# A change to a kernel

A Trainium2 kernel in raw Bass. Each change is traced through the code before it is run; then its result is given, and at the end why.

## The inputs

From the reference program:

~~~python
kernel_name = 'mk_decoder_preln_d4_seqx_r4_55d34e'
~~~

The reference program's inputs, by name, type and shape:

~~~text
x: float32 [8, 100, 256]
ctx_1024: float32 [8, 361, 256]
ctxb_2048x8: float32 [8, 361, 8]
mask_Bx1x1xS2_if1: int32 [8, 1, 1, 361]
mask_BxSxS2_bk0: bool [8, 100, 361]
L0_attn_w_q: float32 [16, 64, 256]
L0_attn_w_k: float32 [16, 64, 256]
L0_attn_w_v: float32 [16, 64, 256]
L0_attn_w_o: float32 [1024, 256]
L0_xattn_Wq: float32 [256, 256]
L0_xattn_bq: float32 [256]
L0_xattn_Wk: float32 [256, 256]
L0_xattn_bk: float32 [256]
L0_xattn_Wv: float32 [256, 256]
L0_xattn_bv: float32 [256]
L0_xattn_Wo: float32 [256, 256]
L0_xattn_bo: float32 [256]
L0_ffn_Ws1: float32 [256, 128]
L0_ffn_Ws2: float32 [128, 256]
L0_ffn_W1: float32 [8, 256, 128]
L0_ffn_W2: float32 [8, 128, 256]
L0_ffn_Wr: float32 [256, 8]
L1_attn_Wq: float32 [256, 256]
L1_attn_bq: float32 [256]
L1_attn_Wk: float32 [256, 256]
L1_attn_bk: float32 [256]
L1_attn_Wv: float32 [256, 256]
L1_attn_bv: float32 [256]
L1_attn_Wo: float32 [256, 256]
L1_attn_bo: float32 [256]
L1_xattn_Wq: float32 [256, 256]
L1_xattn_bq: float32 [256]
L1_xattn_Wk: float32 [256, 256]
L1_xattn_bk: float32 [256]
L1_xattn_Wv: float32 [256, 256]
L1_xattn_bv: float32 [256]
L1_xattn_Wo: float32 [256, 256]
L1_xattn_bo: float32 [256]
L1_ffn_gate_w: float32 [256, 8]
L1_ffn_gate_b: float32 [8]
L1_ffn_w1: float32 [8, 256, 1024]
L1_ffn_b1: float32 [8, 1024]
L1_ffn_w2: float32 [8, 1024, 256]
L1_ffn_b2: float32 [8, 256]
L1_ffn_ws1: float32 [256, 1024]
L1_ffn_bs1: float32 [1024]
L1_ffn_ws2: float32 [1024, 256]
L1_ffn_bs2: float32 [256]
L2_attn_delta: float32 [256, 2, 1]
L2_attn_alpha: float32 [256, 2, 1]
L2_attn_beta: float32 [256, 2, 1]
L2_attn_gamma: float32 [256, 2]
L2_attn_omega: float32 [256]
L2_xattn_Wq: float32 [256, 256]
L2_xattn_Wkv: float32 [512, 256]
L2_xattn_Wout: float32 [256, 256]
L2_ffn_Wr: float32 [8, 256]
L2_ffn_W1: float32 [8, 256, 1024]
L2_ffn_W2: float32 [8, 1024, 256]
L3_attn_q_c: float32 [64, 256]
L3_attn_beta: float32 [16]
L3_attn_Wq: float32 [256, 256]
L3_attn_bq: float32 [256]
L3_attn_Wk: float32 [256, 256]
L3_attn_bk: float32 [256]
L3_attn_Wv: float32 [256, 256]
L3_attn_bv: float32 [256]
L3_attn_Wo: float32 [256, 256]
L3_attn_bo: float32 [256]
L3_xattn_Wq: float32 [256, 256]
L3_xattn_Wk: float32 [256, 256]
L3_xattn_Wv: float32 [256, 256]
L3_xattn_Wo: float32 [256, 256]
L3_xattn_bo: float32 [256]
L3_ffn_Wg: float32 [256, 256]
L3_ffn_bg: float32 [256]
L3_ffn_We: float32 [8, 256, 256]
L3_ffn_be: float32 [8, 256]
~~~

## The kernel

This version passes the check below. Parts that the changes do not touch are left out, as marked.

~~~python
from contextlib import ExitStack
import numpy as np
import concourse.bass as bass
from concourse import mybir
B, S, E = 8, 100, 256
P = 128
KC = E // P
SKV = 361
CH = 121
NCH = 3
PADKV = CH * NCH
LAST = SKV - CH * (NCH - 1)
EPS = 1e-5
# ... lines 14 to 19 left out
I32 = mybir.dt.int32
# ... lines 21 to 25 left out
        self.nc, self.ctx, self.dram = nc, ctx, dram
        self.x = ctx.enter_context(nc.sbuf_tensor("x", [S, B, E], F32))
        self.ident = ctx.enter_context(nc.sbuf_tensor("ident", [P, P], F32))
        self.stats = ctx.enter_context(nc.sbuf_tensor("stats", [S, B, 6], F32))
        self.moments = ctx.enter_context(nc.sbuf_tensor("moments", [S, B, 2], F32))
        self.std = ctx.enter_context(nc.sbuf_tensor("std", [S, B, 1], F32))
        self.rstd = ctx.enter_context(nc.sbuf_tensor("rstd", [S, B, 1], F32))
        self.wide = ctx.enter_context(nc.psum_tensor("wide", [P, 4, 512], F32))
        self.turned = ctx.enter_context(nc.psum_tensor("turned", [P, 2, 512], F32))
        self.summed = ctx.enter_context(nc.psum_tensor("summed", [P, 2, 512], F32))
        self.tiles = None
        self.sems = []
    def sem(self, name):
        self.sems.append(self.nc.alloc_semaphore(name=name))
# ... lines 40 to 49 left out
def load_weights(sp, net, pairs, loaded):
    for tile, source in pairs:
        sp.dma_start(tile, source).then_inc(loaded, 16)
    return 16 * len(pairs)
# ... lines 54 to 64 left out
def norm_stats_scalar(act, net, var_ready, std_ready):
    act.wait_ge(var_ready, 1)
    act.activation(net.std[:], net.std[:], ACT.Sqrt).then_inc(std_ready, 1)
def normalise(dve, net, out, b):
    return dve.tensor_scalar(out, net.x[:, b, :], net.moments[:, b, 0:1], net.rstd[:, b, :],
                             ALU.subtract, ALU.mult)
def keep_busy(pe, net, count):
    for _ in range(count):
        pe.matmul(net.summed[:, 1, 0:P], net.ident[:], net.ident[:], start=True, stop=True)
# ... lines 74 to 79 left out
class Context:
    def __init__(self, net, ctx, name):
        self.tile = ctx.enter_context(net.nc.sbuf_tensor(name, [P, B, KC, SKV], F32))
        self.parts = ((0, 2), (2, 5), (5, B))
        self.loaded = [net.nc.alloc_semaphore(name=f"{name}_loaded{n}") for n in range(len(self.parts))]
    def load(self, sp, net, which=(0, 1, 2)):
# ... lines 86 to 89 left out
        for (b0, _), loaded in zip(self.parts, self.loaded):
            if b0 == b:
                engine.wait_ge(loaded, 16)
class RowTiles:
    def __init__(self, net, ctx, name):
        self.kt = ctx.enter_context(net.nc.sbuf_tensor(name + "_kt", [P, 2, B, KC, PADKV], F32))
        self.q4 = ctx.enter_context(net.nc.sbuf_tensor(name + "_q4", [P, 2, B, KC, S], F32))
class Ahead:
    KEYS = [("k", b, m) for b in range(B) for m in range(KC)]
    V_PARTS = ((0, 2), (2, NCH))
    def __init__(self, net, ctx):
        self.net = net
        self.kt = ctx.enter_context(net.nc.sbuf_tensor("ahead_kt", [P, B, KC, SKV], F32))
        self.v = ctx.enter_context(net.nc.sbuf_tensor("ahead_v", [CH, B, NCH, E], F32))
        self.wk = ctx.enter_context(net.nc.sbuf_tensor("ahead_wk", [P, KC, E], F32))
        self.wv = ctx.enter_context(net.nc.sbuf_tensor("ahead_wv", [P, KC, E], F32))
# ... lines 106 to 111 left out
    def project(self, pe, what, u):
        kind, b, i = what
        bank, ctxt = self.bank(u), self.net.context.tile
# ... lines 115 to 118 left out
        for c in range(*self.V_PARTS[i]):
            at = (c - self.V_PARTS[i][0]) * E
# ... lines 121 to 124 left out
    def copy(self, act, what, u):
        kind, b, i = what
        bank = self.bank(u)
# ... lines 128 to 136 left out
class Soon:
    KEYS = [(b, m) for b in range(B) for m in range(KC)]
# ... lines 139 to 144 stand in the diff
        self.net = net
        self.wk, self.wv = sb("wk", [P, KC, E]), sb("wv", [P, KC, E])
        self.bk, self.bv = sb("bk", [P, KC]), sb("bv", [P, E])
        self.energy, self.gates = sb("energy", [CH, B * NCH, 8]), sb("gates", [CH, B * NCH])
        self.kd = sb("kd", [P, self.SLOTS, KC, PADKV])
# ... lines 150 to 155 stand in the diff
        sp.dma_start(self.bk[:], dram["l1x_bk"]).then_inc(self.keys_loaded, 16)
        sp.dma_start(self.wv[:], dram["l1x_wv"]).then_inc(self.values_loaded, 16)
# ... lines 158 to 172 left out
def l0_attn(net):
    nc, dram = net.nc, net.dram
    H, D = 16, 64
    HD = H * D
    MC = HD // P
    PAIRS = B // 2
    OCTETS = 2 * B
    PS = 2 * S
    J = MC // 2
    HALF = HD // 2
# ... lines 183 to 186 left out
        pair, at = divmod(o, 4)
# ... lines 188 to 206 left out
    RING = 3
    with ExitStack() as ctx:
        def sb(name, shape, dt=F32):
            return ctx.enter_context(nc.sbuf_tensor("l0a_" + name, shape, dt))
        wq, wk, wv = (sb(n, [P, KC, HD]) for n in ("wq", "wk", "wv"))
        wo = sb("wo", [P, MC, E])
        causal = sb("causal", [S, S])
        xn = sb("xn", [S, 2, 2, E])
        xt = sb("xt", [P, 2, KC, PS])
        qt, kt = sb("qt", [P, 2, MC, PS]), sb("kt", [P, 2, MC, PS])
# ... lines 217 to 223 left out
        sem = {n: net.sem("l0a_" + n) for n in (
            "x0_loaded", "x1_loaded", "ident_loaded", "qk0_loaded", "qk1_loaded", "causal_loaded", "wv_loaded", "wo_loaded",
            "var_ready", "std_ready", "xn_ready", "unit_psum", "unit0_free", "unit1_free", "unit2_free",
            "s_psum", "s_taken", "s_ready", "e_ready", "p_ready", "pt_psum", "pt_ready", "y_psum", "y_ready")}
        unit_free = [sem[f"unit{i}_free"] for i in range(RING)]
# ... lines 229 to 238 left out
                sp.dma_start(net.ident[:], dram["ident"]).then_inc(sem["ident_loaded"], 16)
# ... lines 240 to 259 left out
                        pe.wait_ge(sem["xn_ready"], n + 1)
# ... lines 261 to 370 left out
                    act.wait_ge(sem["var_ready"], n + 1)
                    act.activation(net.std[:, b0:b1], net.std[:, b0:b1], ACT.Sqrt).then_inc(sem["std_ready"], 1)
# ... lines 373 to 398 left out
                pool.wait_ge(sem["xn_ready"], 1)
# ... lines 400 to 417 left out
                def normal(pair):
                    if pair >= 2:
                        wait_written(dve, ("xt", pair - 2, 0))
                    for a in range(2):
                        last = normalise(dve, net, xn[:, pair % 2, a, :], 2 * pair + a)
                    last.then_inc(sem["xn_ready"], 1)
                def moments(b0, b1):
                    for b in range(b0, b1):
                        dve.bn_stats(net.stats[:, b, :], net.x[:, b, :])
                    dve.drain()
                    for b in range(b0, b1):
                        dve.bn_aggr(net.moments[:, b, :], net.stats[:, b, :])
                    dve.drain()
                    dve.tensor_scalar(net.std[:, b0:b1], net.moments[:, b0:b1, 1:2], EPS, None, ALU.add).then_inc(sem["var_ready"], 1)
                def invert(b0, b1, ready):
                    dve.wait_ge(sem["std_ready"], ready)
# ... lines 434 to 459 left out
def cross_attn16(net, name, rope=False, biases=False, key_mask=False, fresh=False, spread=False):
    nc, dram = net.nc, net.dram
    H, D, V, Q = 16, 16, 32, 4
    W = D + 1
    NQ = H // Q
    QUADS = B * NQ
    SCALE = D ** -0.5
    R = 32
    MASKED = -2.0 ** 100
    TURN = (2, 3, 0, 1)
    LOW = 400
    HALF = B // 2
    COLS = HALF * S
    GROUPS = tuple((b, b + 2) for b in range(0, B, 2)) if spread else ((0, 2), (2, 4), (4, B))
    ctxt = None if fresh else net.context.tile
    kt, q4 = net.tiles.kt, net.tiles.q4
# ... lines 476 to 488 stand in the diff
        if rope:
            cos, sin = sb("cos", [P, SKV]), sb("sin", [P, SKV])
        bo = sb("bo", [S, E]) if name + "_bo" in dram else None
        if key_mask:
            maskrow = sb("maskrow", [B, KC, PADKV])
# ... lines 494 to 500 stand in the diff
        pt = pt[0:CH, 0:2 * Q * NCH * S].rearrange("p (h c s) -> p h c s", h=2 * Q, c=NCH)
        q2 = sb("q2", [P, 2, S])
        v1 = net.soon.v1 if spread else net.given.v1 if fresh else sb("v1", [CH, B, NCH, H * W + V - W])
# ... lines 504 to 508 left out
        sem = {n: net.sem(name + "_" + n) for n in (
            "wk_loaded", "wv_loaded", "wq_loaded", "wo_loaded", "rope_loaded", "words_loaded", "row_loaded",
            "var_ready", "std_ready", "ones_ready", "q4_clear", "kt_clear", "mask_ready", "mask_stored", "valid_ready",
            "unit_psum", "unit0_free", "unit1_free", "unit2_free", "unit3_free", "xn_ready", "xt_ready", "some_ready", "moved", "rotated",
            "v_psum", "v_ready", "k_ready", "q_ready", "kt0_spread", "kt1_spread", "kt2_spread", "q0_spread", "q1_spread",
            "kt0_pool", "kt1_pool", "kt2_pool", "q0_pool", "q1_pool", "mask_spread",
            "s_psum", "m_ready", "mt_psum", "q2_ready", "t_even", "t_odd", "p_ready", "w_psum", "sums_ready",
            "back_psum", "y_ready", "yt_psum", "yt_ready", "out_psum", "out_done")}
        unit_free = [sem[f"unit{i}_free"] for i in range(4)]
        kt_spread = net.soon.kt_spread if spread else [sem[f"kt{i}_spread"] for i in range(len(GROUPS))]
        q_spread = [sem[f"q{i}_spread"] for i in range(2)]
# ... lines 520 to 523 left out
        wide = net.wide
        scored = (net.turned[:, 0, :], net.turned[:, 1, :], net.summed[:, 0, :], net.summed[:, 1, :])
        v_bank = (net.turned, net.summed)
        SPREAD = 16 * (P // D) // (1 if fresh else 2)
# ... lines 528 to 539 left out
        def freed(bank):
            return sum(u % 4 == bank for u in range(UNITS))
# ... lines 542 to 554 left out
        with nc.Block() as block:
            @block.sync
            def _(sp):
                if not fresh:
                    load_weights(sp, net, [(wk[:], dram[name + "_wk"])] + ([(bk[:], dram[name + "_bk"])] if biases else []), sem["wk_loaded"])
                if rope:
                    load_weights(sp, net, [(cos[:], dram["rope_cos"]), (sin[:], dram["rope_sin"])], sem["rope_loaded"])
                if not fresh:
                    load_weights(sp, net, [(wv[:], dram[name + "_wv"])] + ([(bv[:], dram[name + "_bv"] if rope else dram[name + "_bv"].partition_broadcast(P))] if biases else []),
# ... lines 564 to 570 stand in the diff
                if key_mask:
                    sp.wait_ge(sem["mask_ready"], 1)
                    sp.dma_start(dram_mask, maskrow[:]).then_inc(sem["mask_stored"], 16)
                    sp.wait_ge(sem["mask_stored"], 16)
                    for jj in range(2):
                        sp.dma_start(kt[W::R, jj], dram_mask.partition_broadcast(Q)).then_inc(sem["mask_spread"], 16)
                def spread_queries(half):
                    if fresh and half == 0:
                        sp.wait_ge(sem["q4_clear"], 1)
                    sp.wait_ge(sem["q_ready"], KC * (half + 1))
                    for j in range(0, P // D, 1 if fresh else 2):
                        to = R * (j % Q) + 1
                        sp.dma_start(q4[to:to + D, j // Q, half * HALF:(half + 1) * HALF], qt[j * D:(j + 1) * D, half * HALF:(half + 1) * HALF]).then_inc(q_spread[half], 16)
                def spread_keys(group):
                    b0, b1 = GROUPS[group]
                    if fresh:
                        sp.wait_ge(sem["kt_clear"], b1 // 2)
                    else:
                        sp.wait_ge(sem["kt_clear"], 1)
                        sp.wait_ge(sem["k_ready"], KC * b1)
                    for j in range(0, P // D, 1 if fresh else 2):
                        to = R * (j % Q) + 1
# ... lines 593 to 607 stand in the diff
                    bank = wide[:, u % 4, :]
# ... lines 609 to 614 left out
                        pe.wait_ge(sem["valid_ready"], 1)
                        last = pe.matmul(bank[:, 0:B * NCH], ones[:], valid[:], start=True, stop=True)
                    elif kind == "x":
                        pe.wait_ge(sem["xn_ready"], 2 * b + 2)
# ... lines 619 to 627 left out
                def values(b):
                    if b >= 2:
                        pe.wait_ge(v_free, b - 1)
                    for c in range(NCH):
                        bank = v_bank[c // 2][0:rows_of(c), b % 2, (c % 2) * E:(c % 2 + 1) * E]
# ... lines 633 to 635 left out
                def score(n, pair):
                    b, g = n // NQ, n % NQ
                    if pair == 0 and g == 0:
                        for group, (b0, _) in enumerate(GROUPS):
                            if b == b0:
# ... lines 641 to 647 stand in the diff
                    if n >= 1:
                        pe.wait_ge(sem["m_ready"], 2 * (n - 1) + pair + 1)
                    for i in (2 * pair, 2 * pair + 1):
                        pe.matmul(wide[0:S, i, 0:SKV], q4[R * i:R * (i + 1), g % 2, b, g // 2, :], kt[R * i:R * (i + 1), g % 2, b, g // 2, 0:SKV],
# ... lines 652 to 677 left out
                    last.then_inc(sem["w_psum"], 1)
# ... lines 679 to 701 left out
                def project_context():
                    pe.wait_ge(sem["wk_loaded"], 32 if biases else 16)
                    for t in range(B):
# ... lines 705 to 718 left out
                        if t in (2, 3):
                            if t == 2:
# ... lines 721 to 737 stand in the diff
                    pe.wait_ge(sem["row_loaded"], 16)
                score(0, 0)
                score(0, 1)
                if not fresh:
# ... lines 742 to 745 left out
                pe.wait_ge(sem["ones_ready"], 1)
# ... lines 747 to 759 left out
                for b in range(B + 2):
# ... lines 761 to 764 left out
                    if b >= 2:
# ... lines 766 to 773 stand in the diff
                    u = unit["k", b, m]
                    act.wait_ge(sem["unit_psum"], u + 1)
                    if biases:
                        act.activation(kd[:, b, m, 0:SKV], wide[:, u % 4, 0:SKV], ACT.Identity, bias=bk[:, m:m + 1]).then_inc(unit_free[u % 4], 1)
                    else:
                        act.activation(kd[:, b, m, 0:SKV], wide[:, u % 4, 0:SKV], ACT.Copy).then_inc(unit_free[u % 4], 1)
# ... lines 780 to 791 left out
                for t in range(B):
                    if rope and t == 1:
                        values(0)
                    if not rope and not fresh:
                        for m in range(KC):
                            keys(t, m)
# ... lines 798 to 804 stand in the diff
                def exps(n, turns):
                    for j in turns:
                        h = Q * n + j
                        act.wait_ge(t_psum[j % 2], h // 2 + 1)
                        if n >= 2:
                            act.wait_ge(sem["w_psum"], n - 1)
                        act.activation(pt[:, h % 8], scored[j][0:CH, 0:NCH * S].rearrange("s (c t) -> s c t", c=NCH), ACT.Exp).then_inc(sem["p_ready"], 1)
# ... lines 812 to 822 left out
                    act.wait_ge(sem["w_psum"], n + 1)
# ... lines 824 to 837 left out
            def _(pool):
                def spare_values():
                    pool.memset(v1[:, :, :, H * W:], 0.0)
                    pool.memset(v1[:, :, :, 0:H * W].rearrange("s b c (h w) -> s b c h w", w=W)[:, :, :, :, D:W], 1.0).then_inc(sem["ones_ready"], 1)
# ... lines 842 to 850 left out
                if fresh:
# ... lines 852 to 858 stand in the diff
                if fresh and not spread:
                    for pair in range(1, B // 2):
                        pool.memset(kt[:, :, 2 * pair:2 * pair + 2], -1.0)
# ... lines 862 to 877 left out
                    pool.drain().then_inc(sem["q_ready"], KC)
                def spread_queries(half):
                    pool.wait_ge(sem["q_ready"], KC * (half + 1))
                    for j in range(1, P // D, 2):
                        to = R * (j % Q) + 1
                        pool.dma_start(q4[to:to + D, j // Q, half * HALF:(half + 1) * HALF], qt[j * D:(j + 1) * D, half * HALF:(half + 1) * HALF]).then_inc(q_pool[half], 16)
                def spread_keys(group):
                    b0, b1 = GROUPS[group]
                    pool.wait_ge(sem["k_ready"], KC * b1)
                    for j in range(1, P // D, 2):
                        to = R * (j % Q) + 1
# ... lines 889 to 906 left out
            def _(dve):
                def rotate(kind, b):
                    n = place_of[kind, b]
                    if n >= 2:
                        dve.wait_ge(sem["rotated"], n - 1)
                    for m in range(KC):
                        u = unit[kind, b, m]
                        dve.wait_ge(sem["unit_psum"], u + 1)
                        if kind == "k":
                            got, shift, at = wide[:, u % 4, 0:SKV], bk[:, m:m + 1], slice(0, SKV)
                            by_cos, by_sin = cos[:], sin[:]
                            to_cos, to_sin = with_cos[:, n % 2, m, 0:SKV], with_sin[:, n % 2, m, 0:SKV]
                        else:
                            got, shift, at = wide[:, u % 4, 0:COLS].rearrange("p (b s) -> p b s", b=HALF), bq[:, m:m + 1], slice(0, COLS)
                            by_cos, by_sin = (t[:, 0:S].unsqueeze(1).broadcast_to([P, HALF, S]) for t in (cos, sin))
                            to_cos, to_sin = (t[:, n % 2, m].rearrange("p (b s) -> p b s", b=HALF) for t in (with_cos, with_sin))
                        dve.scalar_tensor_tensor(out=to_sin, in0=got, scalar=shift, in1=by_sin, op0=ALU.add, op1=ALU.mult)
# ... lines 924 to 953 stand in the diff
                    for c in range(NCH):
                        last = dve.tensor_copy(values_of(b, c), values_psum(b, c))
                    last.then_inc(v_free, 1)
                def queries(half, m):
                    u = unit["q", half, m]
                    got = wide[:, u % 4, 0:COLS].rearrange("p (b s) -> p b s", b=HALF)
                    dve.wait_ge(sem["unit_psum"], u + 1)
                    dst = qt[:, half * HALF:(half + 1) * HALF, m, :]
                    if biases:
                        dve.tensor_scalar(dst, got, bq[:, m:m + 1], SCALE, ALU.add, ALU.mult).then_inc(unit_free[u % 4], 1)
                    else:
                        dve.tensor_scalar(dst, got, SCALE, None, ALU.mult).then_inc(unit_free[u % 4], 1)
                    dve.drain().then_inc(sem["q_ready"], 1)
                for t in range(B):
# ... lines 968 to 974 left out
                    if key_mask and t == 1:
                        u = unit["some", 0, 0]
                        dve.wait_ge(sem["unit_psum"], u + 1)
# ... lines 978 to 984 stand in the diff
                            for m in range(KC):
                                queries(t - 2, m)
                def highest(n, pair):
                    dve.wait_ge(sem["s_psum"], Q * n + 2 * pair + 2)
                    dve.tensor_reduce(mx[:, n % 2, :].rearrange("s (i r) -> s i r", r=R)[:, 2 * pair:2 * pair + 2, 0:1],
                                      wide[0:S, 2 * pair:2 * pair + 2, 0:SKV], X_AX, ALU.max).then_inc(sem["m_ready"], 1)
# ... lines 991 to 1040 left out
    nc, dram = net.nc, net.dram
    D = 64
    SCALE = D ** -0.5
    HALF = B // 2
# ... lines 1045 to 1053 left out
        def sb(n, shape, dt=F32):
            return ctx.enter_context(nc.sbuf_tensor("l2x_" + n, shape, dt))
        wq, wo = (sb(n, [P, KC, E]) for n in ("wq", "wo"))
        words = sb("words", [S, B, dram["query_mask"].shape[-1]], I32)
        bias = sb("bias", [S, B, SKV])
        xn = sb("xn", [S, B, E])
        xt, qt = sb("xt", [P, KC, B, S]), sb("qt", [P, KC, B, S])
# ... lines 1061 to 1066 left out
        sem = {n: net.sem("l2x_" + n) for n in (
            "wq_loaded", "wo_loaded", "words_loaded", "var_ready", "std_ready", "cleared", "xn_ready",
            "unit_psum", "unit0_free", "unit1_free", "unit2_free", "unit3_free", "s_psum", "m_ready", "e_ready", "p_ready", "t_psum", "pt_ready",
            "y_psum", "yt_ready", "out_psum", "out_done")}
        unit_free = [sem[f"unit{i}_free"] for i in range(RING)]
# ... lines 1072 to 1097 left out
                        pe.wait_ge(sem["xn_ready"], 2 * b + 2)
# ... lines 1099 to 1143 left out
                pe.wait_ge(sem["wq_loaded"], 16)
# ... lines 1145 to 1162 left out
                norm_stats_scalar(act, net, sem["var_ready"], sem["std_ready"])
# ... lines 1164 to 1209 left out
                norm_stats_vector(dve, net, sem["var_ready"], sem["std_ready"])
                for b in range(B):
                    normalise(dve, net, xn[:, b, :], b).then_inc(sem["xn_ready"], 1)
# ... lines 1213 to 1235 left out
                dve.wait_ge(sem["words_loaded"], 16)
# ... lines 1237 to 1250 left out
def top_two_vector(dve, net, t, gap_ready, exp_ready, both=None, both_ready=None):
# ... lines 1252 to 1286 left out
    nc, dram = net.nc, net.dram
# ... lines 1288 to 1290 left out
    HALF = B * S // 2
    HALF_B = B // 2
    with ExitStack() as ctx:
        def sb(n, shape, dt=F32):
            return ctx.enter_context(nc.sbuf_tensor("l0f_" + n, shape, dt))
# ... lines 1296 to 1302 left out
        xn = sb("xn", [S, 2, E])
# ... lines 1304 to 1308 left out
        sem = {n: net.sem("l0f_" + n) for n in (
            "loaded", "w0", "w1", "w2", "var_ready", "std_ready", "xn_ready", "xt_psum", "xt_ready", "l_psum",
            "l_taken", "gap_ready", "exp_ready", "h_psum", "h_ready", "y_psum", "y_added")}
# ... lines 1312 to 1417 left out
def l1_attn(net):
    nc, dram = net.nc, net.dram
    H, D, V, Q, R = 16, 16, 32, 4, 32
    W = D + 1
    NQ = H // Q
    HALF = B // 2
    SQ = 3
    KT = P // D
    soon = net.soon
# ... lines 1427 to 1432 stand in the diff
        wqk, wv, wo = sb("wqk", [P, KC, 2 * E]), sb("wv", [P, KC, E]), sb("wo", [P, KC, E])
        bqk, bv, bo = sb("bqk", [S, 2 * E]), sb("bv", [S, E]), sb("bo", [S, E])
        headmask = sb("headmask", [P, 2])
        pairs = [(wqk[:], dram["l1a_wqk"]), (wv[:], dram["l1a_wv"]), (wo[:], dram["l1a_wo"]), (headmask[:], dram["headmask2"]),
# ... lines 1437 to 1439 left out
        xn = sb("xn", [S, 2, E])
        scratch = sb("scratch", [P, 2 * Q * NQ * S])
        xt = scratch[:, 0:KC * B * S].rearrange("p (k b s) -> p k b s", k=KC, b=B)
        sq = scratch[0:S, KC * B * S:KC * B * S + SQ * 2 * E].rearrange("s (n e) -> s n e", n=SQ)
        num, den = (scratch[0:S, i * Q * NQ * S:(i + 1) * Q * NQ * S].rearrange("s (i j t) -> s i j t", i=Q, j=NQ) for i in range(2))
        qk = sb("qk", [S, B, 2 * E])
        unit = sb("unit", [S, 2 * E])
        norm = sb("norm", [S, B, 2 * H])
# ... lines 1448 to 1454 stand in the diff
        y = sb("y", [S, 2, H, D])
        yt = sb("yt", [P, 2, KC, S])
        sem = {n: net.sem("l1a_" + n) for n in (
# ... lines 1458 to 1463 stand in the diff
            return (h % 8) // 2, 2 * (h // 8) + h % 2
        def heads(b):
            return v1[:, b, 0:H * W].rearrange("s (h w) -> s h w", w=W)
        def key_bank(u):
            return wide[:, u % 4, 0:SKV] if u < AHEAD else summed[:, 0, 0:SKV]
        with nc.Block() as block:
            @block.sync
            def _(sp):
# ... lines 1472 to 1482 stand in the diff
                    b, m = soon.KEYS[u]
# ... lines 1484 to 1568 left out
                def project(b):
                    pe.wait_ge(sem["yt_ready"], b + 1)
# ... lines 1571 to 1576 stand in the diff
                for b in range(B):
                    turn_x(b)
# ... lines 1579 to 1584 left out
                    if b >= B - 2:
                        turn_qk(b - B + 2)
# ... lines 1587 to 1599 stand in the diff
                    if 1 <= n <= B:
                        project_values(n - 1, 0)
# ... lines 1602 to 1604 left out
                        turn_qk(n + 2)
                    if 1 <= n <= B:
# ... lines 1607 to 1612 stand in the diff
                    b, m = soon.KEYS[u]
                    act.wait_ge(sem["k_psum"], u + 1)
                    if u >= AHEAD and u % (2 * KC) == 0:
                        act.wait_ge(soon.kt_spread[b // 2 - 2], 16 * KT)
                    act.activation(soon.kd[:, b % soon.SLOTS, m, 0:SKV], key_bank(u), ACT.Identity, bias=soon.bk[:, m:m + 1]).then_inc(sem["k_taken"], 1)
# ... lines 1618 to 1670 left out
                act.preload_act_table_set("natural_log_exp_and_others")
# ... lines 1672 to 1682 stand in the diff
            @block.gpsimd
            def _(pool):
                def mask(b):
                    pool.wait_ge(sem["qkt_ready"], b + 1)
                    if b >= 2:
                        pool.wait_ge(sem["cos_psum"], Q * (b - 1))
                    for m in range(KC):
                        last = pool.tensor_tensor(qm[:, b % 2, m], qkt[:, b % 2, m, :].unsqueeze(1).broadcast_to([P, 2, S]),
                                                  headmask[:].unsqueeze(2).broadcast_to([P, 2, S]), ALU.mult)
                    last.then_inc(sem["qm_ready"], 1)
                def gate(b):
                    for i, (c0, c1) in enumerate(soon.V_PARTS):
                        pool.wait_ge(sem["v_taken"], 2 * b + i + 1)
                        for c in range(c0, c1):
                            rows = soon.rows_of(c)
                            pool.tensor_tensor(soon.heads(b, c), soon.heads(b, c),
                                               soon.gates[0:rows, b * NCH + c:b * NCH + c + 1].unsqueeze(2).broadcast_to([rows, H, D]), ALU.mult)
# ... lines 1700 to 1718 stand in the diff
            def _(dve):
                norm_stats_vector(dve, net, sem["var_ready"], sem["std_ready"])
                for b in range(B):
                    if b >= 2:
                        dve.wait_ge(sem["xt_psum"], b - 1)
                    normalise(dve, net, xn[:, b % 2, :], b).then_inc(sem["xn_ready"], 1)
# ... lines 1725 to 1792 left out
                dve.wait_ge(sem["gate_exp"], 1)
# ... lines 1794 to 1807 stand in the diff
                        weights(n, 0)
# ... lines 1809 to 1812 left out
                    if 1 <= n <= B:
# ... lines 1814 to 1819 stand in the diff
    nc, dram = net.nc, net.dram
# ... lines 1821 to 1823 left out
    NT = (TOP * B * S + NE * (P - 1)) // P
    MOST = -(-B * S // P)
# ... lines 1826 to 1836 left out
    with ExitStack() as ctx:
        def sb(n, shape, dt=F32):
            return ctx.enter_context(nc.sbuf_tensor("l1f_" + n, shape, dt))
# ... lines 1840 to 1844 left out
        tiles, partition, steps = sb("tiles", [P, NT]), sb("partition", [P, NT]), sb("steps", [P, MOST])
# ... lines 1846 to 2161 left out
        def sb(n, shape, dt=F32):
            return ctx.enter_context(nc.sbuf_tensor("l2a_" + n, shape, dt))
# ... lines 2164 to 2288 left out
        def sb(n, shape, dt=F32):
            return ctx.enter_context(nc.sbuf_tensor("l2f_" + n, shape, dt))
# ... lines 2291 to 2575 left out
        def sb(n, shape, dt=F32):
            return ctx.enter_context(nc.sbuf_tensor("l3a_" + n, shape, dt))
# ... lines 2578 to 2974 left out
        def sb(n, shape, dt=F32):
            return ctx.enter_context(nc.sbuf_tensor("l3f_" + n, shape, dt))
# ... lines 2977 to 3052 left out
                def normal(b, slot, first):
                    if not first:
                        dve.wait_ge(sem["xt_psum"], b - 1)
                    normalise(dve, net, xn[:, slot, :], b).then_inc(sem["xn_ready"], 1)
# ... lines 3057 to 3233 left out
~~~

## The check

Each version is built for the chip and then run in the instruction-level simulator with its race detector on. The run must end, and the outputs must be finite and agree with the reference within bounds. A version can fail by a data race, a semaphore race, a deadlock, NaN or inf, wrong values, a read of memory that it has not written, or a refusal by the build. The simulator fills memory that was never written with NaN and refuses most reads of bytes that still belong to an earlier tile.

## Change 1, to the kernel above

~~~diff
--- before.py
+++ after.py
@@ -139,6 +139,7 @@
     V_PARTS = ((0, 2), (2, NCH))
     SLOTS = 4
     WIDTH = 16 * 17 + 32 - 17
+    QUERIES = ((0, 4), (4, 7), (7, B))
     def __init__(self, net, ctx):
         def sb(name, shape):
             return ctx.enter_context(net.nc.sbuf_tensor("soon_" + name, shape, F32))
@@ -150,6 +151,7 @@
         self.v1 = sb("v1", [CH, B, NCH, self.WIDTH])
         self.keys_loaded, self.values_loaded, self.energy_loaded = (net.nc.alloc_semaphore(name=f"soon_{n}_loaded") for n in ("keys", "values", "energy"))
         self.kt_spread = [net.nc.alloc_semaphore(name=f"soon_kt{n}_spread") for n in range(B // 2)]
+        self.q_spread = [net.nc.alloc_semaphore(name=f"soon_q{n}_spread") for n in range(len(self.QUERIES))]
     def load(self, sp):
         dram = self.net.dram
         sp.dma_start(self.wk[:], dram["l1x_wk"]).then_inc(self.keys_loaded, 16)
@@ -476,13 +478,13 @@
     with ExitStack() as ctx:
         def sb(n, shape, dt=F32):
             return ctx.enter_context(nc.sbuf_tensor(name + "_" + n, shape, dt))
-        wk, wv, wq, wo = (None if fresh and n in ("wk", "wv") else sb(n, [P, KC, E]) for n in ("wk", "wv", "wq", "wo"))
+        wk, wv, wq, wo = (None if spread and n == "wq" or fresh and n in ("wk", "wv") else sb(n, [P, KC, E]) for n in ("wk", "wv", "wq", "wo"))
         kd = None if spread else net.given.kd if fresh else sb("kd", [P, B, KC, PADKV])
         both = sb("both", [P, 2 * B * KC * S])
         xt = both[:, 0:B * KC * S].rearrange("p (k b s) -> p k b s", k=KC, b=B)
         qt = both[:, B * KC * S:2 * B * KC * S].rearrange("p (b k s) -> p b k s", k=KC, b=B)
         sums = both[:].rearrange("p (b g s) -> p b g s", b=B, g=NQ)
-        if biases:
+        if rope:
             bq = sb("bq", [P, KC])
         if rope:
             bk, bv = sb("bk", [P, KC]), sb("bv", [P, KC])
@@ -494,7 +496,7 @@
             dram_mask = nc.dram_tensor(name + "_mask", (B, KC, PADKV), F32).ap()
             valid = sb("valid", [CH, B * NCH])
             ones, some = sb("ones", [CH, P]), sb("some", [P, B])
-        xn = sb("xn", [S, B, E])
+        xn = None if spread else sb("xn", [S, B, E])
         pt = sb("pt", [P, 3 * 2 * KC * COLS] if rope else [P, 2 * Q * NCH * S])
         if rope:
             with_cos, with_sin, moved = (pt[:, i * 2 * KC * COLS:(i + 1) * 2 * KC * COLS].rearrange("p (u m s) -> p u m s", u=2, m=KC) for i in range(3))
@@ -564,7 +566,8 @@
                                  sem["wv_loaded"])
                 if key_mask:
                     load_weights(sp, net, [(maskrow[:].bitcast(I32), dram["key_mask"]), (valid[:].bitcast(I32), dram["key_words"].rearrange("p b c -> p (b c)"))], sem["words_loaded"])
-                load_weights(sp, net, [(wq[:], dram[name + "_wq"])] + ([(bq[:], dram[name + "_bq"])] if biases else []), sem["wq_loaded"])
+                if not spread:
+                    load_weights(sp, net, [(wq[:], dram[name + "_wq"])] + ([(bq[:], dram[name + "_bq"])] if biases else []), sem["wq_loaded"])
                 if not fresh:
                     load_weights(sp, net, [(q4[W::R], dram["mask_on" if key_mask else "mask_off"])], sem["row_loaded"])
                 load_weights(sp, net, [(wo[:], dram[name + "_wo"])] + ([(bo[:], dram[name + "_bo"].partition_broadcast(S))] if bo is not None else []), sem["wo_loaded"])
@@ -593,15 +596,14 @@
                         sp.dma_start(kt[to:to + D, j // Q, b0:b1], kd[j * D:(j + 1) * D, b0:b1]).then_inc(kt_spread[group], 16)
                 if not spread:
                     spread_keys(0)
-                spread_queries(0)
-                if not spread:
+                    spread_queries(0)
                     spread_keys(1)
-                spread_queries(1)
-                if not spread:
+                    spread_queries(1)
                     spread_keys(2)
             @block.tensor
             def _(pe):
-                keep_busy(pe, net, 18 if fresh else 12)
+                if not spread:
+                    keep_busy(pe, net, 18 if fresh else 12)
                 def project(what):
                     u = unit[what]
                     kind, b, m = what
@@ -641,7 +643,11 @@
                                 pe.wait_ge(kt_spread[group], SPREAD)
                                 if not fresh:
                                     pe.wait_ge(kt_pool[group], SPREAD)
-                    if pair == 0 and g == 0 and b % HALF == 0:
+                    if pair == 0 and g == 0 and spread:
+                        for group, (b0, _) in enumerate(net.soon.QUERIES):
+                            if b == b0:
+                                pe.wait_ge(net.soon.q_spread[group], SPREAD)
+                    elif pair == 0 and g == 0 and b % HALF == 0:
                         pe.wait_ge(q_spread[b // HALF], SPREAD)
                         if not fresh:
                             pe.wait_ge(q_pool[b // HALF], SPREAD)
@@ -721,17 +727,18 @@
                                 pe.wait_ge(sem["wq_loaded"], 32 if biases else 16)
                             for m in range(KC):
                                 project(("q", t - 2, m))
-                if fresh:
+                if fresh and not spread:
                     for a in range(HALF):
                         project(("x", a, 0))
                     pe.wait_ge(sem["wq_loaded"], 32 if biases else 16)
                     for half in range(2):
                         for m in range(KC):
                             project(("q", half, m))
-                else:
+                elif not fresh:
                     project_context()
-                for bank in range(4):
-                    pe.wait_ge(unit_free[bank], freed(bank))
+                if not spread:
+                    for bank in range(4):
+                        pe.wait_ge(unit_free[bank], freed(bank))
                 if key_mask:
                     pe.wait_ge(sem["mask_spread"], 32)
                 if not fresh:
@@ -766,8 +773,9 @@
                         project_y(b - 2)
             @block.scalar
             def _(act):
-                norm_stats_scalar(act, net, sem["var_ready"], sem["std_ready"])
-                act.preload_act_table(ACT.Exp)
+                if not spread:
+                    norm_stats_scalar(act, net, sem["var_ready"], sem["std_ready"])
+                    act.preload_act_table(ACT.Exp)
                 if rope:
                     act.wait_ge(sem["wk_loaded"], 32)
                 def keys(b, m):
@@ -798,7 +806,7 @@
                     if t == 1:
                         if rope:
                             values(1)
-                        for a in range(HALF):
+                        for a in range(0 if spread else HALF):
                             turned_x(a)
                     if rope and 2 <= t < B - 1:
                         values(t)
@@ -852,7 +860,7 @@
                     pool.drain().then_inc(sem["ones_ready"], 1)
                 else:
                     spare_values()
-                if fresh:
+                if fresh and not spread:
                     pool.wait_ge(sem["xn_ready"], B)
                     pool.memset(q4[:], 0.0)
                     pool.drain().then_inc(sem["q4_clear"], 1)
@@ -924,30 +932,31 @@
                         dve.scalar_tensor_tensor(out=to_cos, in0=got, scalar=shift, in1=by_cos, op0=ALU.add, op1=ALU.mult).then_inc(unit_free[u % 4], 1)
                     dve.drain()
                     dve.stream_shuffle(moved[:, n % 2, :, at], with_sin[:, n % 2, :, at], HALF_TURN).then_inc(sem["moved"], 1)
-                for b in range(B):
-                    dve.bn_stats(net.stats[:, b, :], net.x[:, b, :])
-                dve.drain()
-                for b in range(B):
-                    dve.bn_aggr(net.moments[:, b, :], net.stats[:, b, :])
-                dve.drain()
-                dve.tensor_scalar(net.std[:], net.moments[:, :, 1:2], EPS, None, ALU.add).then_inc(sem["var_ready"], 1)
-                if rope:
-                    dve.wait_ge(sem["wk_loaded"], 32)
-                    dve.wait_ge(sem["rope_loaded"], 32)
-                    rotate("k", 0)
-                dve.wait_ge(sem["std_ready"], 1)
-                dve.reciprocal(net.rstd[:], net.std[:])
-                dve.drain()
-                for b in range(B):
-                    normalise(dve, net, xn[:, b, :], b).then_inc(sem["xn_ready"], 1)
-                if key_mask:
-                    dve.wait_ge(sem["words_loaded"], 32)
-                    dve.wait_ge(sem["ones_ready"], 1)
-                    dve.tensor_scalar(valid[:], valid[:].bitcast(I32), 0.0, None, ALU.not_equal).then_inc(sem["valid_ready"], 1)
-                    dve.tensor_scalar(maskrow[:], maskrow[:].bitcast(I32), 0.0, MASKED, ALU.is_equal, ALU.mult)
-                    dve.drain().then_inc(sem["mask_ready"], 1)
-                if biases:
-                    dve.wait_ge(sem["wq_loaded"], 32)
+                if not spread:
+                    for b in range(B):
+                        dve.bn_stats(net.stats[:, b, :], net.x[:, b, :])
+                    dve.drain()
+                    for b in range(B):
+                        dve.bn_aggr(net.moments[:, b, :], net.stats[:, b, :])
+                    dve.drain()
+                    dve.tensor_scalar(net.std[:], net.moments[:, :, 1:2], EPS, None, ALU.add).then_inc(sem["var_ready"], 1)
+                    if rope:
+                        dve.wait_ge(sem["wk_loaded"], 32)
+                        dve.wait_ge(sem["rope_loaded"], 32)
+                        rotate("k", 0)
+                    dve.wait_ge(sem["std_ready"], 1)
+                    dve.reciprocal(net.rstd[:], net.std[:])
+                    dve.drain()
+                    for b in range(B):
+                        normalise(dve, net, xn[:, b, :], b).then_inc(sem["xn_ready"], 1)
+                    if key_mask:
+                        dve.wait_ge(sem["words_loaded"], 32)
+                        dve.wait_ge(sem["ones_ready"], 1)
+                        dve.tensor_scalar(valid[:], valid[:].bitcast(I32), 0.0, None, ALU.not_equal).then_inc(sem["valid_ready"], 1)
+                        dve.tensor_scalar(maskrow[:], maskrow[:].bitcast(I32), 0.0, MASKED, ALU.is_equal, ALU.mult)
+                        dve.drain().then_inc(sem["mask_ready"], 1)
+                    if biases:
+                        dve.wait_ge(sem["wq_loaded"], 32)
                 dve.wait_ge(sem["ones_ready"], 1)
                 def values(b):
                     dve.wait_ge(sem["v_psum"], b + 1)
@@ -978,7 +987,7 @@
                         dve.tensor_reduce(some[:], wide[:, u % 4, 0:B * NCH].rearrange("p (b c) -> p b c", c=NCH), X_AX, ALU.max).then_inc(unit_free[u % 4], 1)
                         dve.drain()
                         dve.tensor_scalar(some[:], some[:], 0.0, SCALE, ALU.is_gt, ALU.mult).then_inc(sem["some_ready"], 1)
-                    if t in (2, 3):
+                    if t in (2, 3) and not spread:
                         if rope:
                             rotate("q", t - 2)
                         else:
@@ -1427,6 +1436,9 @@
     AHEAD = 8
     KEYS = len(soon.KEYS)
     GROUPS = B // 2
+    QUERIES = soon.QUERIES
+    SCALE = D ** -0.5
+    LOW = 400
     with ExitStack() as ctx:
         def sb(n, shape, dt=F32):
             return ctx.enter_context(nc.sbuf_tensor("l1a_" + n, shape, dt))
@@ -1448,7 +1460,10 @@
         qkt = sb("qkt", [P, 2, 2 * KC, S])
         qm = sb("qm", [P, 2, KC, 2, S])
         v1 = sb("v1", [S, B, H * W + V - W])
-        shift = sb("shift", [S, 1])
+        shift, eps = sb("shift", [S, 1]), sb("eps", [S, 1])
+        bq = sb("bq", [P, KC])
+        xq = wqk[:].rearrange("p k e -> p (k e)")[:, 0:KC * HALF * S].rearrange("p (k b s) -> p k b s", k=KC, b=HALF)
+        qt = scratch[:, 0:B * KC * S].rearrange("p (b k s) -> p b k s", b=B, k=KC)
         wt = net.tiles.q4[0:S].rearrange("s r b k t -> s (r b k t)").rearrange("s (n i j t) -> s n i j t", n=2, i=Q, j=NQ)
         sums = sb("sums", [P, 2, NQ, S])
         rs = sb("rs", [S, H])
@@ -1458,6 +1473,7 @@
             "loaded", "var_ready", "std_ready", "xn_ready", "xt_psum", "xt_ready", "qkv_psum", "qkv_ready", "sq_ready", "sum_ready",
             "root_ready", "qk_ready", "qkt_psum", "qkt_ready", "qm_ready", "cos_psum", "cos_read", "den_ready", "wt_ready", "w_psum", "sums_ready",
             "back_psum", "y_ready", "yt_psum", "yt_ready", "out_psum", "out_done", "cleared", "padded", "x_ready",
+            "moments_ready", "rstd_ready", "xm_ready", "xq_psum", "xq_ready", "wq_loaded", "q_psum", "q_taken", "q_ready", "q4_clear",
             "k_psum", "k_taken", "k_ready", "v_psum", "v_taken", "gate_sum", "gate_exp", "gate_ready")}
         wide, turned, summed = net.wide, net.turned, net.summed
         def bank_and_place(h):
@@ -1472,11 +1488,21 @@
                 load_weights(sp, net, pairs, sem["loaded"])
                 sp.wait_ge(sem["padded"], 1)
                 for n in range(GROUPS):
+                    if n == 2:
+                        sp.wait_ge(sem["qkv_psum"], B)
+                        sp.dma_start(wv[:], dram["l1x_wq"]).then_inc(sem["wq_loaded"], 16)
+                        sp.dma_start(bq[:], dram["l1x_bq"]).then_inc(sem["wq_loaded"], 16)
                     sp.wait_ge(sem["k_ready"], 2 * KC * (n + 1))
                     slot = 2 * (n % 2)
                     for j in range(KT):
                         to = R * (j % Q) + 1
                         sp.dma_start(net.tiles.kt[to:to + D, j // Q, 2 * n:2 * n + 2], soon.kd[j * D:(j + 1) * D, slot:slot + 2]).then_inc(soon.kt_spread[n], 16)
+                sp.wait_ge(sem["q4_clear"], 1)
+                for n, (b0, b1) in enumerate(QUERIES):
+                    sp.wait_ge(sem["q_ready"], n + 1)
+                    for j in range(KT):
+                        to = R * (j % Q) + 1
+                        sp.dma_start(net.tiles.q4[to:to + D, j // Q, b0:b1], qt[j * D:(j + 1) * D, b0:b1]).then_inc(soon.q_spread[n], 16)
             @block.tensor
             def _(pe):
                 def project_keys(u):
@@ -1571,6 +1597,30 @@
                     for k in range(KC):
                         last = pe.matmul(summed[0:S, 1, E:2 * E], yt[:, b % 2, k, :], wo[:, k, :], start=k == 0, stop=k == KC - 1)
                     last.then_inc(sem["out_psum"], 1)
+                def turn_next(b):
+                    if b + 3 < B:
+                        pe.wait_ge(sem["cos_read"], 2 * (b + 3) + 1)
+                    else:
+                        pe.wait_ge(sem["cos_read"], 2 * B)
+                    pe.wait_ge(sem["xm_ready"], b + 1)
+                    if b >= 1:
+                        pe.wait_ge(sem["xq_ready"], b)
+                    for k in range(KC):
+                        last = pe.transpose(wide[:, k, LOW:LOW + S], xn[:, b % 2, k * P:(k + 1) * P], net.ident[0:S, 0:S])
+                    last.then_inc(sem["xq_psum"], 1)
+                def project_queries(n):
+                    b0, b1 = QUERIES[n]
+                    if n == 0:
+                        pe.wait_ge(sem["wq_loaded"], 32)
+                    pe.wait_ge(sem["xq_ready"], b1)
+                    if n >= 1:
+                        pe.wait_ge(sem["q_taken"], n)
+                    at = b0 % HALF
+                    for m in range(KC):
+                        for k in range(KC):
+                            last = pe.matmul(wide[:, 2 + m, 0:(b1 - b0) * S], wv[:, k, m * P:(m + 1) * P],
+                                             xq[:, k, at:at + b1 - b0, :].rearrange("p b s -> p (b s)"), start=k == 0, stop=k == KC - 1)
+                    last.then_inc(sem["q_psum"], 1)
                 pe.wait_ge(soon.keys_loaded, 32)
                 for u in range(4):
                     project_keys(u)
@@ -1587,13 +1637,15 @@
                 pe.wait_ge(sem["qkv_ready"], B)
                 pe.wait_ge(sem["cleared"], 1)
                 pe.wait_ge(soon.values_loaded, 32)
-                for n in range(B + 3):
+                for n in range(B + 4):
+                    if n >= 4:
+                        turn_next(n - 4)
                     if n < B:
                         cosines(n, 0)
                         project_keys(AHEAD + n)
                     if 1 <= n <= B:
                         weigh(n - 1)
-                    if n >= 3:
+                    if 3 <= n <= B + 2:
                         project(n - 3)
                     if n < B:
                         cosines(n, 1)
@@ -1607,6 +1659,9 @@
                         project_values(n - 1, 1)
                     if 2 <= n <= B + 1:
                         turn_y(n - 2)
+                    for i, (_, b1) in enumerate(QUERIES):
+                        if b1 == n - 3:
+                            project_queries(i)
             @block.scalar
             def _(act):
                 def copy_keys(u):
@@ -1672,11 +1727,28 @@
                 act.wait_ge(sem["gate_sum"], 1)
                 act.activation(soon.gates[:], soon.gates[:], ACT.Exp, scale=-1.0).then_inc(sem["gate_exp"], 1)
                 act.wait_ge(sem["cleared"], 1)
-                for n in range(B + 3):
-                    if n >= 3:
+                def deviation(b):
+                    act.wait_ge(sem["moments_ready"], b + 1)
+                    act.activation(net.std[:, b, :], net.moments[:, b, 1:2], ACT.Ln, bias=eps[:])
+                    act.drain()
+                    act.activation(net.rstd[:, b, :], net.std[:, b, :], ACT.Exp, scale=-0.5).then_inc(sem["rstd_ready"], 1)
+                def copy_next(b):
+                    act.wait_ge(sem["xq_psum"], b + 1)
+                    if b + 4 < B:
+                        act.wait_ge(sem["cos_psum"], Q * (b + 4) + 2)
+                    if b == HALF:
+                        act.wait_ge(sem["q_psum"], 1)
+                    act.activation(xq[:, :, b % HALF, :], wide[:, 0:KC, LOW:LOW + S], ACT.Copy).then_inc(sem["xq_ready"], 1)
+                for n in range(B + 4):
+                    if 3 <= n <= B + 2:
                         copy_yt(n - 3)
+                    if n >= 4:
+                        copy_next(n - 4)
                     if n < B:
                         scores(n, 0)
+                    if 3 <= n <= B + 2:
+                        deviation(n - 3)
+                    if n < B:
                         scores(n, 1)
                     if n + 2 < B:
                         copy_qkt(n + 2)
@@ -1700,19 +1772,24 @@
                 pool.memset(soon.kd[:, :, :, SKV:PADKV], 0.0)
                 pool.drain().then_inc(sem["padded"], 1)
                 pool.memset(shift[:], 1.1)
+                pool.memset(eps[:], EPS)
                 pool.memset(v1[:, :, H * W:], 0.0)
                 pool.memset(v1[:, :, 0:H * W].rearrange("s b (h w) -> s b h w", w=W)[:, :, :, D:W], 1.0)
                 pool.memset(soon.v1[:, :, :, H * W:], 0.0)
                 pool.memset(soon.v1[:, :, :, 0:H * W].rearrange("s b c (h w) -> s b c h w", w=W)[:, :, :, :, D:W], 1.0).then_inc(sem["cleared"], 1)
                 pool.wait_ge(sem["loaded"], n_loaded)
+                for b in range(2):
+                    mask(b)
                 pool.wait_ge(sem["xn_ready"], B)
                 pool.tensor_tensor(net.x[:], net.x[:], bo[:].unsqueeze(1).broadcast_to([S, B, E]), ALU.add).then_inc(sem["x_ready"], 1)
-                for b in range(2):
-                    mask(b)
                 pool.wait_ge(sem["gate_ready"], 1)
                 for n in range(B):
                     if n + 2 < B:
                         mask(n + 2)
+                    if n == B - 1:
+                        pool.wait_ge(sem["w_psum"], B)
+                        pool.memset(net.tiles.q4[:], 0.0)
+                        pool.drain().then_inc(sem["q4_clear"], 1)
                     gate(n)
                 pool.drain()
             @block.vector
@@ -1794,14 +1871,34 @@
                 dve.tensor_scalar(soon.gates[:], soon.gates[:], 1.0, None, ALU.add)
                 dve.drain()
                 dve.reciprocal(soon.gates[:], soon.gates[:]).then_inc(sem["gate_ready"], 1)
+                def moments(b):
+                    dve.drain()
+                    dve.bn_stats(net.stats[:, b, :], net.x[:, b, :])
+                    dve.drain()
+                    dve.bn_aggr(net.moments[:, b, :], net.stats[:, b, :])
+                    dve.drain().then_inc(sem["moments_ready"], 1)
+                def normal(b):
+                    dve.wait_ge(sem["rstd_ready"], b + 1)
+                    if b >= 2:
+                        dve.wait_ge(sem["xq_psum"], b - 1)
+                    normalise(dve, net, xn[:, b % 2, :], b).then_inc(sem["xm_ready"], 1)
+                def queries(n):
+                    b0, b1 = QUERIES[n]
+                    dve.wait_ge(sem["q_psum"], n + 1)
+                    for m in range(KC):
+                        last = dve.tensor_scalar(qt[:, b0:b1, m, :], wide[:, 2 + m, 0:(b1 - b0) * S].rearrange("p (b s) -> p b s", s=S), bq[:, m:m + 1], SCALE,
+                                                 ALU.add, ALU.mult)
+                    last.then_inc(sem["q_taken"], 1)
+                    dve.drain().then_inc(sem["q_ready"], 1)
                 dve.wait_ge(sem["x_ready"], 1)
-                for n in range(B + 3):
+                for n in range(B + 4):
                     if n == HALF - 2:
                         inverse(HALF)
                     if 1 <= n <= B:
                         take(n - 1)
-                    if n >= 3:
+                    if 3 <= n <= B + 2:
                         add(n - 3)
+                        moments(n - 3)
                     if n + 2 < B:
                         shorten(n + 2)
                     if n < B:
@@ -1814,6 +1911,13 @@
                         values(n - 1, 1)
                     if n < B:
                         weights(n, 1)
+                    if 3 <= n <= B + 2:
+                        normal(n - 3)
+                    if n == B:
+                        dve.wait_ge(sem["wq_loaded"], 32)
+                    for i, (_, b1) in enumerate(QUERIES):
+                        if b1 == n - 3:
+                            queries(i)
                 dve.drain()
 @sublayer
 def l1_ffn(net):
~~~

### Trace

1. The diff in order.
   - `Soon`: `QUERIES = ((0,4),(4,7),(7,8))` and three `q_spread` semaphores.
   - `cross_attn16`: with `spread`, no `wq`, `xn`, `bq`, norm, query projection, `q4` clear or `unit_free` waits; `score` waits `soon.q_spread`.
   - `l1_attn` buffers: `eps`, `bq`, `xq` over `wqk`, `qt` over `scratch`, ten semaphores.
   - Sync: `l1x_wq` into `wv`, `l1x_bq` into `bq`, then `q4` spreads.
   - PE: `turn_next` (wide banks 0, 1, columns 400 to 499), `project_queries` (wide banks 2, 3, columns from 0).
   - ACT: `deviation`, `copy_next`. Pool: `eps`, reordered masks, `q4` clear. DVE: `moments`, `normal`, `queries`. Loops run to B + 4.

2. Can the DMA into `wv` land under a reader? Sync waits `qkv_psum` at B = 8, the count of the query, key and value projections, then starts two DMAs, each adding 16 to `wq_loaded`. PE waits 32, the full total, so no partial arrival can pass it. The DVE waits 32 only at n == B, but `queries(0)` runs when b1 = 4 equals n - 3, so at n = 7. Does it read `bq` unordered? It first waits `q_psum` 1, which PE raises after its own wait for 32. That chain orders the bias.

3. `xq` takes KC*HALF*S = 800 of the 1024 columns of `wqk`. Its first write, `copy_next(0)`, follows `xq_psum` 1; PE raises that in its main loop, after the projections that read `wqk`, and matmuls complete in program order by the Trainium skill's page on TensorE. The slot is b % 4. `copy_next(4)` reuses slot 0 and waits `q_psum` 1, so `project_queries(0)` has read it. Group (4,7) uses slots 0 to 2 and group (7,8) slot 3. The indices agree.

4. `qt` takes scratch columns 0 to 1599, which hold `num` too (16*100 columns). The first write is `queries(0)` at n = 7, into columns 0 to 799; `weights(7, 0)` is the last use of those, and `divide(5)` with its drains stands between the two on the DVE queue. The inside of `weights` is left out; no later printed loop call touches `num`. Nothing adverse is visible.

5. Normalisation of the new x. At n = 3 the DVE does `add(0)`, `moments(0)` with drains between, and raises `moments_ready`. ACT's `deviation(0)` waits 1, reads `eps` (Pool writes it ahead of `cleared`, which ACT awaits), drains between Ln and Exp, and raises `rstd_ready`. `normal(0)` waits 1. exp(-0.5 ln(var + eps)) is the reciprocal root. For b = 7, n = 10, the counts are 8 and 8. `xn[:, b % 2]` is rewritten after `xq_psum` b - 1. Values and order hold.

6. Banks 0 and 1. `bank_and_place` gives bank (h % 8)//2 and places 0 to 3, so cosines fill columns 0 to 399; `LOW` = 400 is clear of them. Is the bank clear of other engines in time? `turn_next(0)` at n = 4 waits `cos_read` 7 = 2*3 + 1: first half of batch 3 has been read. At b = 3, n = 7, it waits 13, first half of batch 6. `copy_next(3)` waits `cos_psum` 4*7 + 2 = 30, so the first half of `cosines(7, ·)` has been written before ACT reads banks 0 and 1. At b = 4 the wait is 15 and from b = 5 it is 16. These counts show that the first half covers banks 0 and 1 (two `cos_psum` increments, one `cos_read`), the second half banks 2 and 3. The added waits cover banks 0 and 1.

7. Banks 2 and 3. `project_queries(0)` runs at the end of PE trip n = 7, where `b1 == n - 3` is 4 == 4. In that trip PE has already issued `cosines(7, 1)`, which puts the last batch's second half into banks 2 and 3. The new code then writes `wide[:, 2 + m, 0:(b1 - b0) * S]`, columns 0 to 399 of those banks, exactly the cosine columns. What makes it wait for their reader?
   - `pe.wait_ge(sem["wq_loaded"], 32)` concerns the weights.
   - `pe.wait_ge(sem["xq_ready"], b1)` asks for 4, raised by `copy_next(3)`. In ACT's trip 7 the order is `copy_yt(4)`, `copy_next(3)`, `scores(7, 0)`, `deviation(4)`, `scores(7, 1)`. The increment precedes both score calls.
   - `q_taken` is waited only for n >= 1.
   - The last `cos_read` wait passed by `turn_next(3)` is 13; the total for batch 7's second half is 16, first demanded by `turn_next(5)` at n = 9.

8. Do calls between `cosines(7, 1)` and the new matmuls close it indirectly? `project_values(6, 1)` and `turn_y(5)`, among others, sit there; their bodies are left out. Their subjects are batches 6 and 5. On the DVE, `values(6, 1)` stands before `weights(7, 1)`, so a `v_taken` wait can imply at most the first half's work of batch 7. After `weights(7, 1)` the DVE does only `normal(4)` and `queries(0)`, neither awaited by those calls. ACT after `scores(7, 1)` offers only `copy_qkt`, skipped for n + 2 = 9. No printed edge orders the read of batch 7's second half before PE's write. The Trainium skill's PSUM page states that a TensorE write and another engine's access to one bank and quadrant collide, and that the hardware does not arbitrate.

9. Remaining places. `project_queries(1)` at n = 10 waits `xq_ready` 7 and `q_taken` 1; group 2 at n = 11 waits 8 and 2; the DVE reads match. Pool clears `q4` after `w_psum` 8, raised by `weigh(7)` at PE n = 8, when `wt` has been read. Sync waits `q4_clear`, then `q_ready` 1, 2, 3. Each `q_spread` gets 16 DMAs of 16 = 256, and `SPREAD` is 16*(128//16) = 256. No wait cycle appears: `copy_next(4)` needs `q_psum` 1 from PE trip 7, whose waits need nothing of ACT past its trip 7. The callers of `cross_attn16` are left out.

10. The riskiest access is the first query projection into wide banks 2 and 3 while the last cosines there still await their reader. Overwriting would also spoil scores, but the unordered pair is met first by a race detector. A hidden wait inside `project_values` or `turn_y` is the main way out. The forecast is a data race on PSUM.

Verdict before the run: it fails with a data race (chance of passing: 24 in 100).

### Result

The version failed with a data race.

~~~text
PsumBankConflict: PSUM bank conflict (core 0): PE WRITE(wide) and the earlier Activation READ(wide) both use PSUM bank 2, partitions 0-31, and nothing orders them: the earlier instruction is Activation instruction #463 and engine PE is only synchronized with Activation instructions through #459.
Prior Instruction I-5776 : ACT Activation out=[dt.float32@l1a_scratch_set+800:[[3200, 100], [1, 800]]] in=[dt.float32@wide_set+1024:[[2048, 100], [512, 2], [1, 400]], 1, 1, 0] func=ActivationFunctionType.Square  update:S[l1a_cos_read]++1
Current Instruction I-5424 :  PE Matmult wait:S[l1a_xq_ready]>=4 out=[dt.float32@wide_set+1024:[[2048, 128], [1, 400]]] in=[dt.float32@l1a_wqk_set:[[1024, 128], [1, 400]], dt.float32@l1a_wv_set:[[512, 128], [1, 128]]] start_tensor_calc=True stop_tensor_calc=False tile_size=(128, 128) tile_position=(0, 0) 
~~~

## Trying a fix

Step 7 found it: Activation #463 is the `Square` of the second half of `cosines(7, 1)`, raising `l1a_cos_read` to 16; PE is only synchronized through #459. PE needs `cos_read` 16. Likely alike: the `qt` spreads may outlive their block's buffers.

~~~diff
--- before.py
+++ after.py
@@ -1504,4 +1504,6 @@
                         to = R * (j % Q) + 1
                         sp.dma_start(net.tiles.q4[to:to + D, j // Q, b0:b1], qt[j * D:(j + 1) * D, b0:b1]).then_inc(soon.q_spread[n], 16)
+                for n in range(len(QUERIES)):
+                    sp.wait_ge(soon.q_spread[n], 16 * KT)
             @block.tensor
             def _(pe):
@@ -1613,4 +1615,5 @@
                     if n == 0:
                         pe.wait_ge(sem["wq_loaded"], 32)
+                        pe.wait_ge(sem["cos_read"], 2 * B)
                     pe.wait_ge(sem["xq_ready"], b1)
                     if n >= 1:
~~~

Two increments of `cos_read` for each of eight batches make 16, so the wait covers the last read of banks 2 and 3. `cosines(7, 1)` is issued before it, so `scores(7, 1)` can likely finish and no cycle forms. The sync waits ask for 256 per group, the whole of their own 16 DMAs, before `l1a_scratch` is released. A hidden reader in left-out lines, or a later fault in the next block, is the remaining risk. Chance of passing: 77 in 100.

The patched version passed the check.

The run confirms that `cos_read` 16 orders the read before the write, without a deadlock; the patched version was not run on a chip. That wait cures the fault. The waits on `soon.q_spread` were not run alone, so their need is unproven: that the buffers are released under the DMAs is a guess at left-out lines. They hold sync until the spreads land. In the forecast, "256 per group, the whole of their own 16 DMAs" is false: 8 DMAs of 16 give 128.

## Why change 1 failed

The rule, which the message states, is that PE may not write a PSUM bank that Activation reads in the same 32-partition quadrant when nothing orders the two. Before the change, no printed line of that loop's calls wrote banks 2 and 3 after the last cosines; the bodies of `weigh`, `project_values` and `turn_y` are left out.

A run on the chip could go wrong too: the Trainium skill's PSUM page says such a collision is not arbitrated, is reported as an error and mostly gives the reader wrong data.

The trace in hindsight. The forecast was right, and by the real cause; step 7 decided it.

Step 9 is false in "16 DMAs of 16 = 256" and "16*(128//16) = 256": `KT` is 128//16 = 8, so each semaphore gets 8 * 16 = 128, and `SPREAD` is 128. The two still agree, so its conclusion about that wait stands.

Step 8 rested on left-out bodies of `project_values` and `turn_y`; the failing run settles that they give no edge here. Its list of the calls in between omits `project_values(6, 0)` and `back(5)`, which stand there too. Step 9's claim of no wait cycle, and step 4 on the inside of `weights`, also rested on left-out lines. The failing run settled neither. The patched version ran to its end with agreeing outputs and no race reported, which bears both out for that version, where PE also waits for `cos_read` 16.

To carry over. When new instructions of one engine write PSUM banks that another engine reads, check that a wait, or a chain of waits, orders them after the last earlier read of those banks; an increment issued before that read on the reader's queue does not cover it.
